# Waits for the residual tile and the output bias in the attention pass of the fused decoder

A Trainium2 kernel in raw Bass, reviewed for correctness before it was run.

## The reference

~~~python
import numpy as np
import jax
import jax.numpy as jnp
def _softmax(x, axis=-1):
    return jax.nn.softmax(x, axis=axis)
def _gelu(x):
    return jax.nn.gelu(x, approximate=True)
def _silu(x):
    return jax.nn.silu(x)
def _sigmoid(x):
    return jax.nn.sigmoid(x)
def _layernorm(x, axis=-1, eps=1e-05):
    m = jnp.mean(x, axis=axis, keepdims=True)
    v = jnp.var(x, axis=axis, keepdims=True)
    return (x - m) / jnp.sqrt(v + eps)
def _scatter_add(tgt, idx, src, axis=0):
    return tgt.at[idx].add(src)
def _segment_sum(src, seg, n):
    return jax.ops.segment_sum(src, seg, n)
kernel_name = 'mk_decoder_preln_d1_seqx_r2_0d7545'
def setup_inputs(seed: int=0):
    np.random.seed(seed)
    _w = jnp.asarray
    def _rec_inputs():
        import jax
        import jax.numpy as jnp
        _rk = jax.random.key(seed)
        x = -0.0003929 + 0.9999 * jax.random.normal(jax.random.fold_in(_rk, 1), (16, 256, 512), jnp.float32)
        _lenS = 256 - jax.random.randint(jax.random.fold_in(_rk, 7), (16,), 0, max(1, 256 // 4) + 1, jnp.int32)
        _lenS2 = 256 - jax.random.randint(jax.random.fold_in(_rk, 8), (16,), 0, max(1, 256 // 4) + 1, jnp.int32)
        _ctx_1024P = jax.random.normal(jax.random.fold_in(_rk, 11), (16, 16, 512), jnp.float32)
        _ctx_1024c = jax.random.dirichlet(jax.random.fold_in(_rk, 511), 0.3 * jnp.ones((16,), jnp.float32), (16, 256))
        _ctx_1024t = jnp.einsum('bsk,bkd->bsd', _ctx_1024c, _ctx_1024P)
        _ctx_1024t = _ctx_1024t * jax.lax.rsqrt(jnp.mean(jnp.square(_ctx_1024t)) + 1e-12) * 0.953939
        ctx_1024 = 2.81802e-05 + 1.00001 * (_ctx_1024t + 0.3 * jax.random.normal(jax.random.fold_in(_rk, 611), (16, 256, 512), jnp.float32))
        fside_BxSxS2_0 = 0.000173663 + 1.0001 * jax.random.normal(jax.random.fold_in(_rk, 12), (16, 256, 256), jnp.float32)
        return (x, ctx_1024, fside_BxSxS2_0)
    x, ctx_1024, fside_BxSxS2_0 = _rec_inputs()
    def _L0_attn_setup():
        import math
        import jax, jax.numpy as jnp
        import numpy as np
        N, T, C = (4, 1024, 512)
        H, HS = (16, 64)
        LAYER_ID, N_LAYERS = (1, 12)
        _EPS = math.exp(-LAYER_ID / N_LAYERS)
        EPS_R = _EPS / 2.0
        EPS_K = _EPS + 0.3 * LAYER_ID / (N_LAYERS - 1)
        EPS_V = _EPS
        def _time_interp(x, eps):
            Tn = x.shape[1]
            curr = jnp.pad(x, ((0, 0), (1, 0), (0, 0)))[:, :Tn]
            prev = jnp.pad(x, ((0, 0), (0, 1), (0, 0)))[:, 1:]
            return eps * curr + (1.0 - eps) * prev
        key = jax.random.key(seed)
        ks = jax.random.split(key, 9)
        s = 1.0 / math.sqrt(C)
        return {'x': jax.random.normal(ks[0], (N, T, C), dtype=jnp.float32), 'Wr': jax.random.normal(ks[1], (H * HS, C), dtype=jnp.float32) * s, 'br': jax.random.normal(ks[2], (H * HS,), dtype=jnp.float32) * 0.01, 'Wk': jax.random.normal(ks[3], (H * HS, C), dtype=jnp.float32) * s, 'bk': jax.random.normal(ks[4], (H * HS,), dtype=jnp.float32) * 0.01, 'Wv': jax.random.normal(ks[5], (H * HS, C), dtype=jnp.float32) * s, 'bv': jax.random.normal(ks[6], (H * HS,), dtype=jnp.float32) * 0.01, 'Wo': jax.random.normal(ks[7], (C, H * HS), dtype=jnp.float32) * s, 'bo': jax.random.normal(ks[8], (C,), dtype=jnp.float32) * 0.01, 'time_decay': jnp.full((H * HS,), 0.1, dtype=jnp.float32), 'U': jnp.full((H * HS,), 0.1, dtype=jnp.float32)}
    _L0_attn_all = _L0_attn_setup()
    _L0_attn_in = {k: v for k, v in _L0_attn_all.items() if k in ('Wr', 'br', 'Wk', 'bk', 'Wv', 'bv', 'Wo', 'bo', 'time_decay', 'U')}
    del _L0_attn_all
    def _L0_xattn_setup():
        import jax, jax.numpy as jnp
        import numpy as np
        B, N, D = (8, 1024, 512)
        NUM_HEADS = 16
        D_HEAD = D // NUM_HEADS
        key = jax.random.key(seed)
        ks = jax.random.split(key, 12)
        s = 1.0 / np.sqrt(D)
        return {'query': jax.random.normal(ks[0], (B, N, D), jnp.float32), 'key': jax.random.normal(ks[1], (B, N, D), jnp.float32), 'value': jax.random.normal(ks[2], (B, N, D), jnp.float32), 'score_matrix': jax.random.normal(ks[3], (B, N, N), jnp.float32), 'Wq': jax.random.normal(ks[4], (D, D), jnp.float32) * s, 'bq': jnp.zeros((D,), jnp.float32), 'Wk': jax.random.normal(ks[5], (D, D), jnp.float32) * s, 'bk': jnp.zeros((D,), jnp.float32), 'Wv': jax.random.normal(ks[6], (D, D), jnp.float32) * s, 'bv': jnp.zeros((D,), jnp.float32), 'Wo': jax.random.normal(ks[7], (D, D), jnp.float32) * s, 'bo': jnp.zeros((D,), jnp.float32)}
    _L0_xattn_all = _L0_xattn_setup()
    _L0_xattn_in = {k: v for k, v in _L0_xattn_all.items() if k in ('Wq', 'bq', 'Wk', 'bk', 'Wv', 'bv', 'Wo', 'bo')}
    del _L0_xattn_all
    def _L0_ffn_setup():
        import jax, jax.numpy as jnp
        import numpy as np
        DIM = 512
        def _reference_tuple_inner(x, W_r, W_k, W_v, mu_r, mu_k):
            B, T, C = x.shape
            x_prev = jnp.concatenate([jnp.zeros((B, 1, C), x.dtype), x[:, :-1, :]], axis=1)
            xr = mu_r * x + (1.0 - mu_r) * x_prev
            xk = mu_k * x + (1.0 - mu_k) * x_prev
            r = jax.nn.sigmoid(jnp.einsum('btc,dc->btd', xr, W_r))
            k = jnp.einsum('btc,dc->btd', xk, W_k)
            k_act = jnp.square(jax.nn.relu(k))
            out = r * jnp.einsum('btc,dc->btd', k_act, W_v)
            new_state = x[:, -1, :]
            return (out, new_state)
        key = jax.random.key(seed)
        ks = jax.random.split(key, 6)
        B, T, C = (8, 1024, DIM)
        x = jax.random.normal(ks[0], (B, T, C), dtype=jnp.float32)
        s = 1.0 / np.sqrt(C)
        W_r = jax.random.uniform(ks[1], (C, C), jnp.float32, -s, s)
        W_k = jax.random.uniform(ks[2], (C, C), jnp.float32, -s, s)
        W_v = jax.random.uniform(ks[3], (C, C), jnp.float32, -s, s)
        mu_r = jax.random.uniform(ks[4], (C,), jnp.float32)
        mu_k = jax.random.uniform(ks[5], (C,), jnp.float32)
        return {'x': x, 'W_r': W_r, 'W_k': W_k, 'W_v': W_v, 'mu_r': mu_r, 'mu_k': mu_k}
    _L0_ffn_all = _L0_ffn_setup()
    _L0_ffn_in = {k: v for k, v in _L0_ffn_all.items() if k in ('W_r', 'W_k', 'W_v', 'mu_r', 'mu_k')}
    del _L0_ffn_all
    return {'x': x, 'ctx_1024': ctx_1024, 'fside_BxSxS2_0': fside_BxSxS2_0, 'L0_attn_Wr': _L0_attn_in['Wr'], 'L0_attn_br': _L0_attn_in['br'], 'L0_attn_Wk': _L0_attn_in['Wk'], 'L0_attn_bk': _L0_attn_in['bk'], 'L0_attn_Wv': _L0_attn_in['Wv'], 'L0_attn_bv': _L0_attn_in['bv'], 'L0_attn_Wo': _L0_attn_in['Wo'], 'L0_attn_bo': _L0_attn_in['bo'], 'L0_attn_time_decay': _L0_attn_in['time_decay'], 'L0_attn_U': _L0_attn_in['U'], 'L0_xattn_Wq': _L0_xattn_in['Wq'], 'L0_xattn_bq': _L0_xattn_in['bq'], 'L0_xattn_Wk': _L0_xattn_in['Wk'], 'L0_xattn_bk': _L0_xattn_in['bk'], 'L0_xattn_Wv': _L0_xattn_in['Wv'], 'L0_xattn_bv': _L0_xattn_in['bv'], 'L0_xattn_Wo': _L0_xattn_in['Wo'], 'L0_xattn_bo': _L0_xattn_in['bo'], 'L0_ffn_W_r': _L0_ffn_in['W_r'], 'L0_ffn_W_k': _L0_ffn_in['W_k'], 'L0_ffn_W_v': _L0_ffn_in['W_v'], 'L0_ffn_mu_r': _L0_ffn_in['mu_r'], 'L0_ffn_mu_k': _L0_ffn_in['mu_k']}
def reference(x, ctx_1024, fside_BxSxS2_0, L0_attn_Wr, L0_attn_br, L0_attn_Wk, L0_attn_bk, L0_attn_Wv, L0_attn_bv, L0_attn_Wo, L0_attn_bo, L0_attn_time_decay, L0_attn_U, L0_xattn_Wq, L0_xattn_bq, L0_xattn_Wk, L0_xattn_bk, L0_xattn_Wv, L0_xattn_bv, L0_xattn_Wo, L0_xattn_bo, L0_ffn_W_r, L0_ffn_W_k, L0_ffn_W_v, L0_ffn_mu_r, L0_ffn_mu_k):
    import jax
    import jax.numpy as jnp
    def _L0_attn_ref(x, Wr, br, Wk, bk, Wv, bv, Wo, bo, time_decay, U):
        import math
        import jax, jax.numpy as jnp
        import numpy as np
        N, T, C = (4, 1024, 512)
        H, HS = (16, 64)
        LAYER_ID, N_LAYERS = (1, 12)
        _EPS = math.exp(-LAYER_ID / N_LAYERS)
        EPS_R = _EPS / 2.0
        EPS_K = _EPS + 0.3 * LAYER_ID / (N_LAYERS - 1)
        EPS_V = _EPS
        def _time_interp(x, eps):
            Tn = x.shape[1]
            curr = jnp.pad(x, ((0, 0), (1, 0), (0, 0)))[:, :Tn]
            prev = jnp.pad(x, ((0, 0), (0, 1), (0, 0)))[:, 1:]
            return eps * curr + (1.0 - eps) * prev
        n, t, c = x.shape
        R = (_time_interp(x, EPS_R) @ Wr.T + br).reshape(n, t, H, HS)
        K = (_time_interp(x, EPS_K) @ Wk.T + bk).reshape(n, t, H, HS)
        V = (_time_interp(x, EPS_V) @ Wv.T + bv).reshape(n, t, H, HS)
        w = jax.nn.relu(time_decay).reshape(1, 1, H, HS)
        t_rem = (t - jnp.arange(1, t + 1, dtype=x.dtype)).reshape(1, t, 1, 1)
        W = -w * t_rem
        e = jnp.exp(jnp.clip(W + K, -20.0, 10.0))
        past_attention = jnp.cumsum(e * V, axis=1)
        past_energy = jnp.cumsum(e, axis=1)
        shift = lambda a: jnp.pad(a, ((0, 0), (1, 0), (0, 0), (0, 0)))[:, :t]
        eu = jnp.exp(jnp.clip(U.reshape(1, 1, H, HS) + K, -20.0, 10.0))
        A = shift(past_attention) + eu * V
        B = shift(past_energy) + eu
        WKV = A / B
        out = (jax.nn.sigmoid(R) * WKV).reshape(n, t, -1) @ Wo.T + bo
        return out
    def _L0_xattn_ref(query, key, value, score_matrix, Wq, bq, Wk, bk, Wv, bv, Wo, bo):
        import jax, jax.numpy as jnp
        import numpy as np
        B, N, D = (8, 1024, 512)
        NUM_HEADS = 16
        D_HEAD = D // NUM_HEADS
        Q = jnp.einsum('bnd,ed->bne', query, Wq) + bq
        K = jnp.einsum('bnd,ed->bne', key, Wk) + bk
        V = jnp.einsum('bnd,ed->bne', value, Wv) + bv
        scores = (jnp.einsum('bqd,bkd->bqk', Q, K) + score_matrix) / jnp.sqrt(jnp.asarray(D_HEAD, jnp.float32))
        weights = jax.nn.softmax(scores, axis=-1)
        out = jnp.einsum('bqk,bkd->bqd', weights, V)
        return jnp.einsum('bnd,ed->bne', out, Wo) + bo
    def _L0_ffn_ref(x, W_r, W_k, W_v, mu_r, mu_k):
        import jax, jax.numpy as jnp
        import numpy as np
        DIM = 512
        def _reference_tuple_inner(x, W_r, W_k, W_v, mu_r, mu_k):
            B, T, C = x.shape
            x_prev = jnp.concatenate([jnp.zeros((B, 1, C), x.dtype), x[:, :-1, :]], axis=1)
            xr = mu_r * x + (1.0 - mu_r) * x_prev
            xk = mu_k * x + (1.0 - mu_k) * x_prev
            r = jax.nn.sigmoid(jnp.einsum('btc,dc->btd', xr, W_r))
            k = jnp.einsum('btc,dc->btd', xk, W_k)
            k_act = jnp.square(jax.nn.relu(k))
            out = r * jnp.einsum('btc,dc->btd', k_act, W_v)
            new_state = x[:, -1, :]
            return (out, new_state)
        return _reference_tuple_inner(x, W_r, W_k, W_v, mu_r, mu_k)[0]
    x = x + _L0_attn_ref(_layernorm(x, axis=-1), L0_attn_Wr, L0_attn_br, L0_attn_Wk, L0_attn_bk, L0_attn_Wv, L0_attn_bv, L0_attn_Wo, L0_attn_bo, L0_attn_time_decay, L0_attn_U)
    x = x + _L0_xattn_ref(_layernorm(x, axis=-1), ctx_1024, ctx_1024, fside_BxSxS2_0, L0_xattn_Wq, L0_xattn_bq, L0_xattn_Wk, L0_xattn_bk, L0_xattn_Wv, L0_xattn_bv, L0_xattn_Wo, L0_xattn_bo)
    x = x + _L0_ffn_ref(_layernorm(x, axis=-1), L0_ffn_W_r, L0_ffn_W_k, L0_ffn_W_v, L0_ffn_mu_r, L0_ffn_mu_k)
    return x
_drawn_inputs = setup_inputs
def setup_inputs(seed=0):
    import zlib
    import numpy as np
    out = dict(_drawn_inputs(seed))
    spreads = {'L0_attn_time_decay': (0.10000000149011612, 0.2),
     'L0_attn_U': (0.10000000149011612, 0.6),
     'L0_xattn_bq': (0.0, 0.1),
     'L0_xattn_bk': (0.0, 0.8),
     'L0_xattn_bv': (0.0, 0.1),
     'L0_xattn_bo': (0.0, 0.1)}
    factors = {'L0_attn_br': 8.0,
     'L0_attn_bk': 8.0,
     'L0_attn_bv': 8.0,
     'L0_attn_bo': 6.124,
     'L0_ffn_W_r': 4.365,
     'L0_ffn_mu_r': 8.0}
    for name, (base, spread) in spreads.items():
        noise = np.random.default_rng([zlib.crc32(name.encode()), seed]).standard_normal(out[name].shape)
        drawn = base * np.exp(spread * noise) if base else spread * noise
        out[name] = jnp.asarray(drawn.astype(out[name].dtype))
    for name, factor in factors.items():
        out[name] = (out[name] * factor).astype(out[name].dtype)
    return out
~~~

## The kernel before

This version failed with a data race:

~~~text
RaceCondition: Single-core race (core 0)
READ(xres) without proper synchronization with prior op WRITE(xres) that updates a_res_in to 48, but this READ only waited on a_res_in >= 32. The prior op is SDMA packets on HWDGE queue of SP (qSPDynamicHW) engines 0,1,2,3,4,5,6,7,8,9,10,11,12,13,14,15 (#45 on engine 0).
Prior Instruction I-176 :  SP DMACopy out=[dt.float32@xres_set:[[2048, 128], [512, 4], [1, 512]], R64[SP_bcreg0_lo:SP_bcreg0_hi]] in=[dt.float32@in_x_set:R[SP_tmp_174][[512, 128], [65536, 4], [1, 512]], R64[SP_bcreg0_lo:SP_bcreg0_hi]] queue=qSPDynamicHW mode=Copy oob_is_err=True cce_op=AluOpType.bypass single_packet=False ant_dge_precooked=True  update:S[a_res_in]+=16
Current Instruction I-5041 :  PL TensorTensor wait:S[a_res_in]>=R[Pool_tmp_5038] out=[dt.float32@xres_set:[[2048, 128], [1, 512]]] in=[dt.float32@xres_set:[[2048, 128], [1, 512]], dt.float32@a_bo_set:[[512, 128], [1, 512]]] op=AluOpType.add 
~~~

Parts that the change does not touch are left out, as marked.

~~~python
import math
from contextlib import ExitStack
import concourse.bass as bass
from concourse import mybir
F32 = mybir.dt.float32
F32R = mybir.dt.float32r
ALU = mybir.AluOpType
ACT = mybir.ActivationFunctionType
AX = mybir.AxisListType
P = 128
B, T, C = 16, 256, 512
BT = 2
NT = B // BT
N = BT * T
SUB = N // P
KC = C // P
H = 1024
HC = H // P
LN_EPS = 1e-5
EPS = math.exp(-1.0 / 12.0)
MIX = {"k": EPS + 0.3 / 11.0, "v": EPS, "r": EPS / 2.0}
CLIP_LO, CLIP_HI = math.exp(-20.0), math.exp(10.0)
SIG_CAP = 2.0 ** 60
LN_SHIFT = 21
TABLES = "natural_log_exp_and_others"
LAG = 2
# ... lines 27 to 66 left out
class Shared:
    def __init__(self, nc, ctx):
        def sb(name, shape):
            return ctx.enter_context(nc.sbuf_tensor(name, shape, F32))
# ... lines 71 to 80 left out
        self.ffn_turned, self.xt_left, self.diffed, self.r_mixed, self.r_high, self.r_rest, self.margin = (
            ctx.enter_context(nc.semaphore(n)) for n in ("ffn_turned", "xt_left", "diffed", "r_mixed", "r_high",
                                                         "r_rest", "margin"))
        self.r_split, self.r_proj, self.ffn_stats = (
            ctx.enter_context(nc.semaphore(n)) for n in ("r_split", "r_proj", "ffn_stats"))
# ... lines 86 to 92 left out
        self.x1_stored, self.x2_stored = (ctx.enter_context(nc.semaphore(n)) for n in ("x1_stored", "x2_stored"))
        self.bank = [ctx.enter_context(nc.psum_tensor(f"bank{j}", [P, N], F32)) for j in range(8)]
        self.bias_folded = ctx.enter_context(nc.semaphore("bias_folded"))
        self.fold_hi = {m: self.slot(f"b_{m}_hi", F32R, j) for m, j in (("wq", 12), ("wk", 13), ("wv", 10), ("wo", 11))}
        self.fold_lo = {m: self.slot(f"b_{m}_lo", F32R, 2 * j) for j, m in enumerate(("wq", "wk", "wv", "wo"))}
        self.fold_high, self.wq_rest, self.wk_rest, self.fold_done, self.bias_left = (
            ctx.enter_context(nc.semaphore(n)) for n in ("fold_high", "wq_rest", "wk_rest", "fold_done", "bias_left"))
# ... lines 100 to 104 left out
        self.bias_in = ctx.enter_context(nc.semaphore("bias_in"))
        self.fold_in = ctx.enter_context(nc.semaphore("fold_in"))
        self.x1_in = ctx.enter_context(nc.semaphore("x1_in"))
        self.ffn_in = ctx.enter_context(nc.semaphore("ffn_in"))
        self.x2_in = ctx.enter_context(nc.semaphore("x2_in"))
# ... lines 110 to 112 left out
def attention_pass(nc, sh, x, w_kvr, wo_t, cols, bo_b, trem, scanmask, ident, x1, cross):
    with ExitStack() as ctx:
        def sb(name, shape, dt=F32):
            return ctx.enter_context(nc.sbuf_tensor("a_" + name, shape, dt))
        def sem(name):
            return ctx.enter_context(nc.semaphore("a_" + name))
        WM = "kvr"
# ... lines 120 to 145 left out
        def turn_bank(i, k):
            return acc[k] if is_first(i) else work
        consts_in, x_in, res_in, stored = sem("consts_in"), sem("x_in"), sem("res_in"), sh.x1_stored
        x0_in = [sem(f"x0_in{s}") for s in range(SUB)]
        chunks_in = [sem(f"chunks_in{j}") for j in range(4)]
# ... lines 151 to 168 left out
        NCONST = 4
        AHEAD = 2
        LAST = NT * HC
# ... lines 172 to 192 left out
        def _(sp):
# ... lines 194 to 198 left out
            for n in range(4 * HC):
                sp.dma_start(raw(n), piece(n)[0]).then_inc(chunks_in[group(n // 4)], 16)
            sp.dma_start(bo_sb[:, :], bo_b).then_inc(res_in, 16)
            sp.dma_start(xres[:, :, :], tile_of(x, 0)).then_inc(res_in, 16)
            sp.wait_ge(turned, KC)
            sp.dma_start(xin[:, :, :], tile_of(x, 1)).then_inc(x_in, 16)
            with sp.Fori(1, NT - 1) as i:
# ... lines 206 to 209 left out
                sp.wait_ge(stored, i * 16)
                sp.dma_start(xres[:, :, :], tile_of(x, i)).then_inc(res_in, 16)
            for i in (NT - 1, NT):
                sp.wait_ge(res_done, i * SUB)
                sp.dma_start(tile_of(x1, i - 1), xres[:, :, :]).then_inc(stored, 16)
                if i < NT:
                    sp.wait_ge(stored, i * 16)
                    sp.dma_start(xres[:, :, :], tile_of(x, i)).then_inc(res_in, 16)
                    for m in WM:
                        sp.wait_ge(proj[m], i * HC + KC)
# ... lines 220 to 412 left out
            in_pairs(act, body)
            first_reciprocal(LAST - 1)
            act.wait_ge(sh.fold_in, 16 * 4)
            for e in range(KC):
                fold_split_high(e, "wq", "wk")
            y_high(LAST - 1, HC - 1)
            act.wait_ge(proj["r"], LAST)
            for e in range(KC):
                fold_split_high(e, "wv", "wo")
        @block.vector
        def _(dve):
            ve = nc.vector
            def split_rest(n):
                dve.wait_ge(whi_done, n + 1)
                ve.tensor_tensor(piece(n)[2], raw(n), piece(n)[1].bitcast(F32),
                                 ALU.subtract).then_inc(wlo_done["kvro"[n % 4]], 1)
            def xt_rest(i, par, k):
                wait(dve, xhi_done, i * KC + k + 1)
                ve.tensor_tensor(xt_lo[par][:, k, :], turn_bank(i, k)[:, :], xt_hi[par][:, k, :].bitcast(F32),
                                 ALU.subtract).then_inc(xlo_done, 1)
            def mix(m, g):
                dve.wait_ge(left[m], g + 1)
                ve.scalar_tensor_tensor(out=ps[m][:, :, 0:T - 1], in0=ps[m][:, :, 1:T], scalar=1.0 - MIX[m],
                                        in1=u3[:, :, 0:T - 1], op0=ALU.mult, op1=ALU.add).then_inc(mixed[m], 1)
            def decayed(g, c):
                dve.wait_ge(eu_exp, g + 1)
                ve.scalar_tensor_tensor(out=ee3[:, :, 1:],
                                        in0=trem_sb[:, :].unsqueeze(1).to_broadcast([P, BT, T]),
                                        scalar=negw[:, c:c + 1], in1=ps["k"][:, :, :],
                                        op0=ALU.mult, op1=ALU.add).then_inc(arg_done, 1)
            def clip(g):
                ve.tensor_scalar(eu[:, :, :], eu[:, :, :], CLIP_LO, CLIP_HI, ALU.max, ALU.min).then_inc(eu_clip, 1)
                dve.wait_ge(e_exp, g + 1)
                ve.tensor_scalar(ee3[:, :, 1:], ee3[:, :, 1:], CLIP_LO, CLIP_HI, ALU.max, ALU.min).then_inc(e_clip, 1)
            def scan_e(g):
                dve.wait_ge(e_clip, g + 1)
                ve.tensor_tensor_scan(ss[:, :], mask_sb[:, :], ee[:, :], 0.0, ALU.mult, ALU.add).then_inc(s_scan, 1)
            def weigh_own(g, c):
                dve.wait_ge(edge_v, g + 1)
                wait(dve, a_done, g)
                ve.scalar_tensor_tensor(out=euv[:, :, :], in0=ps["v"][:, :, :], scalar=col[:, 2, c:c + 1],
                                        in1=eu[:, :, :], op0=ALU.add, op1=ALU.mult).then_inc(euv_done, 1)
            def weigh(g, c):
                dve.wait_ge(s_scan, g + 1)
                ve.scalar_tensor_tensor(out=ee3[:, :, 1:], in0=ps["v"][:, :, :], scalar=col[:, 2, c:c + 1],
                                        in1=ee3[:, :, 1:], op0=ALU.add, op1=ALU.mult).then_inc(ev_done, 1)
            def scan_ev(g):
                dve.wait_ge(ev_done, g + 1)
                ve.tensor_tensor_scan(sv[:, :], mask_sb[:, :], ee[:, :], 0.0, ALU.mult, ALU.add).then_inc(sv_scan, 1)
            def denominator(g):
                dve.wait_ge(t_done, g + 1)
                dve.wait_ge(b_done, g + 1)
                ve.scalar_tensor_tensor(out=ss3[:, :, 0:T], in0=ps["r"][:, :, :], scalar=SIG_CAP,
                                        in1=ss3[:, :, 0:T], op0=ALU.min, op1=ALU.mult).then_inc(d_done, 1)
            def quotient(g):
                dve.wait_ge(rc_done, g + 1)
                dve.wait_ge(a_done, g + 1)
                ve.tensor_tensor(sv3[:, :, 0:T], work3[:, :, :], sv3[:, :, 0:T], ALU.mult).then_inc(q_done, 1)
                ve.tensor_tensor(work3[:, :, :], work3[:, :, :], ss3[:, :, 0:T], ALU.mult).then_inc(rd_done, 1)
            def refine(g):
                dve.wait_ge(rd_done, g + 1)
                dve.wait_ge(q_done, g + 1)
                wait(dve, ylo_done, g)
                ve.scalar_tensor_tensor(out=yy[:, :, :], in0=work3[:, :, :], scalar=2.0, in1=sv3[:, :, 0:T],
                                        op0=ALU.subtract, op1=ALU.mult).then_inc(y_done, 1)
            def statistics(i, s):
                if is_first(i):
                    dve.wait_ge(x0_in[s], 16)
                elif s == 0:
                    dve.wait_ge(x_in, i * 16)
                ve.bn_stats(stats[:, s, :], xin[:, s, :]).then_inc(st_done, 1)
            def aggregate(i):
                for s in range(SUB):
                    ve.bn_aggr(mv[:, s, :], stats[:, s, :]).then_inc(mv_done, 1)
            def residual(i, subs):
                if 0 in subs:
                    wait(dve, wo_done, i * HC + HC)
                    wait(dve, bo_added, i + 1)
                for s in subs:
                    ve.tensor_tensor(xres[:, s, :], xres[:, s, :], acc[s][:, :], ALU.subtract).then_inc(res_done, 1)
            ve.memset(u3[:, :, 0:1], 0.0).then_inc(setup, 1)
            ve.memset(ee3[:, :, 0:1], 0.0)
            for s in range(SUB):
                statistics(0, s)
            dve.wait_ge(st_done, SUB)
            aggregate(0)
            dve.wait_ge(consts_in, 16 * NCONST)
            ve.tensor_scalar(nbr[:, :], col[:, 0, :], -1.0, None, ALU.mult).then_inc(setup, 1)
            ve.tensor_tensor(buk[:, :], col[:, 1, :], col[:, 4, :], ALU.add).then_inc(setup, 1)
            ve.tensor_scalar(negw[:, :], col[:, 3, :], 0.0, -1.0, ALU.max, ALU.mult).then_inc(setup, 1)
            split_rest(0)
            for k in range(KC):
                xt_rest(0, 0, k)
            split_rest(4)
            dve.wait_ge(setup, 4)
            def wide_biases():
                dve.wait_ge(sh.bias_in, 32)
                dve.wait_ge(proj["v"], (NT - 1) * HC + KC)
                for j, b in enumerate((1, 2, 0)):
                    ve.tensor_copy(sh.bwide[:, j, :].rearrange("p (k r) -> p k r", k=KC),
                                   sh.bcol[:, b, :].unsqueeze(2).to_broadcast([P, KC, P])
                                   ).then_inc(bwide_done, 1)
                ve.tensor_tensor_reduce(out=sh.bwide[:, 3, C - KC:], in0=sh.bcol[:, 0, :],
                                        in1=sh.bcol[:, 1, :], scale=1.0, scalar=0.0, op0=ALU.mult,
                                        op1=ALU.add, accum_out=sh.bqk[:, 0:1]).then_inc(dots_done, 1)
                dve.wait_ge(dots_done, 1)
                ve.tensor_copy(sh.bwide[:, 3, 0:P], sh.bqk[:, 0:1].to_broadcast([P, P])
                               ).then_inc(bwide_done, 1)
            def body(i, par):
                for c in range(HC):
                    g = i * HC + c
                    back = c > 0 or not is_first(i)
                    ahead = not is_last(i)
                    if c == 1 and ahead:
                        dve.wait_ge(st_done, (i + 1) * SUB + SUB)
                    mix("k", g)
                    if c == 1 and ahead:
                        aggregate(i + 1)
                    if back:
                        quotient(g - 1)
                    decayed(g, c)
                    if back:
                        refine(g - 1)
                    mix("v", g)
                    clip(g)
                    scan_e(g)
                    weigh_own(g, c)
                    mix("r", g)
                    weigh(g, c)
                    scan_ev(g)
                    if 3 <= c < 3 + KC and ahead:
                        xt_rest(i + 1, 1 - par, c - 3)
                    denominator(g)
                    if is_first(i) and c < HC - AHEAD:
                        split_rest(4 * (c + AHEAD))
                    if c == 0 and ahead:
                        for s in range(SUB):
                            statistics(i + 1, s)
                    if c == 1 and not is_first(i):
                        residual(i - 1, range(SUB))
                    if is_last(i) and c == HC - 2:
                        wide_biases()
            def fold_split_rest(m, e):
                dve.wait_ge(sh.fold_high, 2 * KC * (m == "wv") + 2 * e + 1)
                ve.tensor_tensor(sh.fold_lo[m][:, e, :], sh.fold_raw[m][:, e, :], sh.fold_hi[m][:, e, :].bitcast(F32),
                                 ALU.subtract).then_inc(sh.wq_rest, 1)
            in_pairs(dve, body)
            dve.wait_ge(sh.bias_folded, 1)
            for c in range(KC):
                dve.wait_ge(dots_done, c + 1)
                ve.tensor_tensor_reduce(out=sh.bwide[:, 3, P:2 * P], in0=sh.bank[0][:, c * P:(c + 1) * P],
                                        in1=id_sb[:, :], scale=1.0, scalar=0.0, op0=ALU.mult, op1=ALU.add,
                                        accum_out=sh.qb[:, c:c + 1]).then_inc(dots_done, 1)
            dve.wait_ge(sh.bias_folded, 2)
            ve.tensor_copy(sh.rk_row[:, :], sh.bank[1][:, :]).then_inc(sh.bias_left, 1)
            quotient(LAST - 1)
            refine(LAST - 1)
            fold_split_rest("wq", 0)
            dve.wait_ge(sh.bias_folded, 3)
            ve.tensor_copy(sh.bqk[:, :], sh.bank[0][:, 0:1]).then_inc(sh.bias_left, 1)
            dve.wait_ge(sh.bias_folded, 4)
            ve.tensor_tensor(sh.out_row[:, :], sh.out_row[:, :], sh.bank[2][:, :], ALU.add).then_inc(sh.bias_left, 1)
            for e in range(1, KC):
                fold_split_rest("wq", e)
            for e in range(2):
                fold_split_rest("wv", e)
            residual(NT - 1, range(SUB))
            for e in range(2, KC):
                fold_split_rest("wv", e)
        @block.gpsimd
        def _(pool):
            gp = nc.gpsimd
            def rstd_of(i):
                wait(pool, mv_done, i * SUB + SUB)
                wait(pool, normed, i * SUB)
                gp.tensor_tensor(rstd[:, :], mv[:, :, 1], eps[:, :], ALU.add).then_inc(veps_done, 1)
                gp.tensor_scalar(nmr[:, :], mv[:, :, 0], -1.0, None, ALU.mult).then_inc(nmean_done, 1)
                pool.wait_ge(veps_done, i + 1)
                gp.tensor_tensor(rstd[:, :], rstd[:, :], half[:, :], ALU.pow).then_inc(rstd_made, 1)
                pool.wait_ge(nmean_done, i + 1)
                pool.wait_ge(rstd_made, i + 1)
                gp.tensor_tensor(nmr[:, :], nmr[:, :], rstd[:, :], ALU.mult).then_inc(rstd_done, 1)
            def split_rest(n):
                pool.wait_ge(whi_done, n + 1)
                gp.tensor_tensor(piece(n)[2], raw(n), piece(n)[1].bitcast(F32),
                                 ALU.subtract).then_inc(wlo_done["kvro"[n % 4]], 1)
            def below(g):
                pool.wait_ge(eu_clip, g + 1)
                pool.wait_ge(s_scan, g + 1)
                gp.tensor_tensor(ss3[:, :, 0:T], ss3[:, :, 0:T], eu[:, :, :], ALU.add).then_inc(b_done, 1)
            def above(g):
                pool.wait_ge(euv_done, g + 1)
                pool.wait_ge(sv_scan, g + 1)
                gp.tensor_tensor(sv3[:, :, 0:T], sv3[:, :, 0:T], euv[:, :, :], ALU.add).then_inc(a_done, 1)
            def y_rest(g, c):
                pool.wait_ge(yhi_done, g + 1)
                gp.tensor_tensor(y_lo[:, c % 2, :], flat(yy), y_hi[:, c % 2, :].bitcast(F32),
                                 ALU.subtract).then_inc(ylo_done, 1)
            def add_bias(i, subs):
                if 0 in subs:
                    pool.wait_ge(res_in, i * 16 + 16)
                for s in subs:
                    last = gp.tensor_tensor(xres[:, s, :], xres[:, s, :], bo_sb[:, :], ALU.add)
                if SUB - 1 in subs:
                    last.then_inc(bo_added, 1)
            gp.memset(half[:, :], -0.5).then_inc(consts_set, 1)
            gp.memset(shift[:, :], -LN_SHIFT * math.log(2.0)).then_inc(consts_set, 1)
            gp.memset(eps[:, :], LN_EPS).then_inc(consts_set, 1)
            pool.wait_ge(consts_set, 3)
            rstd_of(0)
            for n in range(1, 4 * AHEAD):
                if n % 4:
                    split_rest(n)
            def body(i, par):
                for c in range(HC):
                    g = i * HC + c
                    if c == 1 and not is_last(i):
                        rstd_of(i + 1)
                    below(g)
                    above(g)
                    if c > 0 or not is_first(i):
                        y_rest(g - 1, (c - 1) % HC)
                    if is_first(i) and c < HC - AHEAD:
                        for m in range(1, 4):
                            split_rest(4 * (c + AHEAD) + m)
                    if c >= HC - SUB and not is_first(i):
                        add_bias(i, (c - HC + SUB,))
                if is_first(i):
                    add_bias(i, range(SUB))
            def fold_split_rest(m, e):
                pool.wait_ge(sh.fold_high, 2 * KC * (m == "wo") + 2 * e + 2)
                gp.tensor_tensor(sh.fold_lo[m][:, e, :], sh.fold_raw[m][:, e, :], sh.fold_hi[m][:, e, :].bitcast(F32),
                                 ALU.subtract).then_inc(sh.wk_rest, 1)
            in_pairs(pool, body)
            pool.wait_ge(sh.bias_folded, 1)
            fold_split_rest("wk", 0)
            y_rest(LAST - 1, HC - 1)
            for e in range(1, KC):
                fold_split_rest("wk", e)
            pool.wait_ge(sh.bias_folded, 4)
            for e in range(KC):
                fold_split_rest("wo", e)
def cross_pass(nc, sh, x1, ctx_in, ctx_t, fside, x2, ffn):
    with ExitStack() as ctx:
        def sb(name, shape, dt=F32):
            return ctx.enter_context(nc.sbuf_tensor("b_" + name, shape, dt))
        def sem(name):
            return ctx.enter_context(nc.semaphore("b_" + name))
        SCALE = 1.0 / math.sqrt(32.0)
        m_hi, m_lo, l_hi, l_lo, xt_hi, xt_lo = (
            sh.slot("b_" + n, F32R, j) for n, j in (("m_hi", 1), ("m_lo", 3), ("l_hi", 5), ("l_lo", 7),
                                                    ("xt_hi", 10), ("xt_lo", 11)))
        ct, cx = sh.slot("b_ct", F32, 8), sh.slot("b_cx", F32, 9)
        out_row, id_sb, xin, xres, stats, mv, rstd, half, eps = (
            sh.out_row, sh.id_sb, sh.xin, sh.xres, sh.stats, sh.mv, sh.rstd, sh.half, sh.eps)
        qb, rk_row, bqk = sh.qb, sh.rk_row, sh.bqk
        row_product = sb("row_product", [P, C])
        q_hi, q_lo = sh.slot("b_q_hi", F32R, 12), sh.slot("b_q_lo", F32R, 13)
        ct_hi, ct_lo = sb("ct_hi", [P, KC, N], F32R), sb("ct_lo", [P, KC, N], F32R)
        cx_hi, cx_lo = sb("cx_hi", [P, SUB, C], F32R), sb("cx_lo", [P, SUB, C], F32R)
        fs, pr = sb("fs", [P, SUB, T]), sb("pr", [P, SUB, T])
        pt_hi, pt_lo = sb("pt_hi", [P, BT, 2 * T], F32R), sb("pt_lo", [P, BT, 2 * T], F32R)
        pc_hi, pc_lo = sb("pc_hi", [P, KC, N], F32R), sb("pc_lo", [P, KC, N], F32R)
        rq_next, rq, mx, nb, rowsum, rinv = (sb(n, [P, SUB]) for n in ("rq_next", "rq", "mx", "nb", "rowsum",
                                                                      "rinv"))
        bank, acc = sh.bank[:4], sh.bank[4:]
        x_in, res_in, cx_in, ct_in, fs_in = (sem(n) for n in ("x_in", "res_in", "cx_in", "ct_in", "fs_in"))
        stored = sh.x2_stored
        fold_done, fold_left = sh.fold_done, sem("fold_left")
        turned, q_proj, sc_done, pt_done, pc_done, out_done = (
            sem(n) for n in ("turned", "q_proj", "sc_done", "pt_done", "pc_done", "out_done"))
        xhi_done, qhi_done, exp_done, pthi_done, pchi_done, cxhi_done, cthi_done, mlhi_done = (
            sem(n) for n in ("xhi_done", "qhi_done", "exp_done", "pthi_done", "pchi_done", "cxhi_done", "cthi_done",
                             "mlhi_done"))
        xlo_done, qlo_done, sc_left, mx_done, nb_done, rinv_done, ptlo_done, pclo_done, res_done = (
            sem(n) for n in ("xlo_done", "qlo_done", "sc_left", "mx_done", "nb_done", "rinv_done", "ptlo_done",
                             "pclo_done", "res_done"))
        st_done, mv_done, normed, rq_made, rq_moved = (
            sem(n) for n in ("st_done", "mv_done", "normed", "rq_made", "rq_moved"))
        veps_done, rstd_done, bo_added, cxlo_done, ctlo_done = (
            sem(n) for n in ("veps_done", "rstd_done", "bo_added", "cxlo_done", "ctlo_done"))
        fwhi_done = sem("fwhi_done")
        def is_second(i):
            return isinstance(i, int) and i == 1
        def turn_bank(i, k):
            return acc[k] if is_second(i) else bank[2 + k % 2]
        def ct_view(i):
            sel = ctx_t[i:i + 1] if isinstance(i, int) else ctx_t[bass.ds(i, 1)]
            return sel.rearrange("o p k n -> p (o k) n")
        def fs_view(i):
            return tile_of(fside, i)
        def ffn_slots(m):
            return sh.ffn_hi[m], sh.ffn_raw[m], sh.ffn_lo[m]
        NFOLD = 2 * KC
        TAIL = 2
        block = ctx.enter_context(nc.Block())
        @block.sync
        def _(sp):
            sp.dma_start(ct[:, :, :], ct_view(0)).then_inc(ct_in, 16)
            sp.dma_start(fs[:, :, :], fs_view(0)).then_inc(fs_in, 16)
            sp.dma_start(cx[:, :, :], tile_of(ctx_in, 0)).then_inc(cx_in, 16)
            sp.wait_ge(sh.x1_stored, 16 * NT)
            sp.dma_start(xres[:, :, :], tile_of(x1, 0)).then_inc(res_in, 16)
            sp.wait_ge(turned, KC)
            sp.wait_ge(rq_made, SUB)
            sp.dma_start(xin[:, :, :], tile_of(x1, 1)).then_inc(x_in, 16)
            sp.wait_ge(turned, 2 * KC)
            sp.wait_ge(rq_made, 2 * SUB)
            sp.dma_start(xin[:, :, :], tile_of(x1, 2)).then_inc(x_in, 16)
            sp.wait_ge(ctlo_done, KC)
            sp.dma_start(ct[:, :, :], ct_view(1)).then_inc(ct_in, 16)
            sp.wait_ge(fold_left, NFOLD)
            for m in "rkv":
                sp.dma_start(sh.ffn_raw[m][:, :, :], ffn[m]).then_inc(sh.ffn_in, 16)
            sp.dma_start(sh.mu_sb[:, :, :], ffn["mu"]).then_inc(sh.ffn_in, 16)
            def body(i):
                more = not is_last(i)
                if more:
                    sp.wait_ge(cxlo_done, (i + 1) * SUB)
                    sp.dma_start(cx[:, :, :], tile_of(ctx_in, i + 1)).then_inc(cx_in, 16)
                    sp.wait_ge(sc_left, i * SUB + SUB)
                    sp.dma_start(fs[:, :, :], fs_view(i + 1)).then_inc(fs_in, 16)
                if not isinstance(i, int) or i <= NT - 3:
                    sp.wait_ge(ctlo_done, (i + 2) * KC)
                    sp.dma_start(ct[:, :, :], ct_view(i + 2)).then_inc(ct_in, 16)
                    sp.wait_ge(rq_made, i * SUB + 3 * SUB)
                    sp.wait_ge(turned, i * KC + 3 * KC)
                    if isinstance(i, int) and i == NT - 3:
                        sp.dma_start(xin[:, :, :], tile_of(x2, 0)).then_inc(sh.x2_in, 16)
                    else:
                        sp.dma_start(xin[:, :, :], tile_of(x1, i + 3)).then_inc(x_in, 16)
                if is_last(i):
                    sp.wait_ge(sh.ffn_turned, KC)
                    sp.dma_start(xin[:, :, :], tile_of(x2, 1)).then_inc(sh.x2_in, 16)
                sp.wait_ge(res_done, i * SUB + SUB)
                sp.dma_start(tile_of(x2, i), xres[:, :, :]).then_inc(stored, 16)
                if more:
                    sp.wait_ge(stored, i * 16 + 16)
                    sp.dma_start(xres[:, :, :], tile_of(x1, i + 1)).then_inc(res_in, 16)
            over_tiles(sp, body, 3)
        @block.tensor
        def _(pe):
            te = nc.tensor
            def cut(a, k, j):
                return a[:, k, j * P:(j + 1) * P]
            def turn(i, k):
                wait(pe, normed, i * SUB + SUB)
                if is_second(i):
                    pe.wait_ge(fold_left, KC + k + 1)
                elif k >= 2:
                    wait(pe, xlo_done, i * KC + k - 1)
                elif not is_first(i):
                    wait(pe, ptlo_done, (i - 2) * BT + k + 1)
                    wait(pe, xlo_done, (i - 1) * KC + k + 3)
                for s in range(SUB):
                    last = te.transpose(turn_bank(i, k)[:, s * P:(s + 1) * P], xin[:, s, k * P:(k + 1) * P],
                                        id_sb[:, :])
                last.then_inc(turned, 1)
            def receptance_ffn(s):
                pe.wait_ge(sh.r_rest, KC)
                pe.wait_ge(sh.r_split, KC)
                three(te, bank[s][:, :],
                      [((cut(sh.mr_hi, k, s), cut(sh.mr_lo, k, s)), (sh.ffn_hi["r"][:, k, :], sh.ffn_lo["r"][:, k, :]))
                       for k in range(KC)]).then_inc(sh.r_proj, 1)
            def turn_ffn(k):
                pe.wait_ge(normed, NT * SUB + SUB)
                if k < 2:
                    pe.wait_ge(ptlo_done, NT * BT - 1 + k)
                else:
                    pe.wait_ge(sh.xt_left, k - 1)
                for s in range(SUB):
                    last = te.transpose(bank[2 + k % 2][:, s * P:(s + 1) * P], xin[:, s, k * P:(k + 1) * P],
                                        id_sb[:, :])
                last.then_inc(sh.ffn_turned, 1)
            def query(i, c):
                early = isinstance(i, int) and i < 2
                def split(k):
                    pe.wait_ge(xlo_done, i * KC + k + 1)
                if c == 0 and not early:
                    wait(pe, xlo_done, i * KC + KC)
                if c >= 2:
                    wait(pe, qlo_done, i * KC + c - 1)
                elif not is_first(i):
                    wait(pe, sc_left, (i - 1) * SUB + c + 1)
                else:
                    wait(pe, fold_left, KC)
                three(te, bank[c % 2][:, :],
                      [((cut(m_hi, k, c), cut(m_lo, k, c)), (xt_hi[:, k, :], xt_lo[:, k, :]))
                       for k in range(KC)], split if c == 0 and early else None).then_inc(q_proj, 1)
            def scores(i, s):
                def split(k):
                    if k in (0, KC - 1):
                        pe.wait_ge(qlo_done, KC if k else KC - 1)
                b = s // 2
                if s == 0:
                    if not is_first(i):
                        wait(pe, qlo_done, i * KC + KC)
                    wait(pe, ctlo_done, i * KC + KC)
                if s < 2:
                    wait(pe, pclo_done, (i - 1) * KC + 3 + s)
                elif not is_first(i) and not is_last(i):
# ... lines 814 to 1163 left out
        def _(pool):
# ... lines 1165 to 1185 left out
            def add_bias(i):
                wait(pool, res_in, i * 16 + 16)
                for s in range(SUB):
                    last = gp.tensor_tensor(xres[:, s, :], xres[:, s, :], out_row[:, :], ALU.add)
# ... lines 1190 to 1216 left out
def ffn_pass(nc, sh, x2, x3):
    with ExitStack() as ctx:
        def sb(name, shape, dt=F32):
            return ctx.enter_context(nc.sbuf_tensor("c_" + name, shape, dt))
        def sem(name):
            return ctx.enter_context(nc.semaphore("c_" + name))
        WM = "rkv"
# ... lines 1224 to 1233 left out
        bank, acc = sh.bank[:4], sh.bank[4:]
        x_in, res_in, stored = sh.x2_in, sem("res_in"), sem("stored")
        turned, r_proj, k_proj, v_done = sh.ffn_turned, sh.r_proj, sem("k_proj"), sem("v_done")
        xt_left = sh.xt_left
# ... lines 1238 to 1247 left out
        TAIL = 2
        block = ctx.enter_context(nc.Block())
        @block.sync
        def _(sp):
            sp.wait_ge(sh.x2_stored, 16 * NT)
            sp.dma_start(xres[:, :, :], tile_of(x2, 0)).then_inc(res_in, 16)
            def body(i):
                if not isinstance(i, int) or i < NT - TAIL:
# ... lines 1256 to 1265 left out
                else:
                    sp.wait_ge(res_done, i * SUB + SUB)
                    sp.dma_start(tile_of(x3, i), xres[:, :, :]).then_inc(stored, 16)
                    sp.wait_ge(stored, i * 16 + 16)
                    sp.dma_start(xres[:, :, :], tile_of(x2, i + 1)).then_inc(res_in, 16)
            over_tiles(sp, body, TAIL)
        @block.tensor
# ... lines 1273 to 1382 left out
        def _(dve):
# ... lines 1384 to 1462 left out
            over_tiles(dve, body, TAIL)
            dve.wait_ge(res_in, NT * 16)
            for s in (1, 3):
                dve.wait_ge(gated, (NT - 1) * SUB + s + 1)
                ve.tensor_tensor(xres[:, s, :], xres[:, s, :], grec[:, s, :], ALU.add).then_inc(odd_res, 1)
        @block.gpsimd
        def _(pool):
# ... lines 1470 to 1485 left out
            def add(i, subs=range(SUB)):
                wait(pool, res_in, i * 16 + 16)
                for s in subs:
                    wait(pool, gated, i * SUB + s + 1)
# ... lines 1490 to 1505 left out
def decoder(nc, a, out):
    x1 = nc.dram_tensor("x_after_attention", (B, T, C), F32, kind="Internal").ap()
    x2 = nc.dram_tensor("x_after_cross", (B, T, C), F32, kind="Internal").ap()
# ... lines 1509 to 1549 left out
def kernel(**inputs):
# ... lines 1551 to 1554 left out
    for name, a in layouts(inputs).items():
        arrays[f"in_{name}"] = a
        args[name] = nc.dram_tensor(f"in_{name}", a.shape, mybir.dt.from_np(a.dtype), kind="ExternalInput").ap()
    out = nc.dram_tensor("out_x", (B, T, C), F32, kind="ExternalOutput").ap()
# ... lines 1559 to 1562 left out
~~~

## The change

The attention pass loads the output bias `bo_sb` and the residual tiles `xres` on the SP queue and counts both on the semaphore `res_in`. GpSimd adds the bias to each residual tile, VectorE then subtracts the PSUM result, and SP stores the tile to `x1` before it loads the next one. The bias load takes the first 16 counts, so the threshold for tile `i` in `add_bias` is set to `i * 16 + 32`. Tile 0 then waits for both loads, and each later tile waits for its own residual load.

~~~diff
--- before.py
+++ after.py
@@ -609,9 +609,9 @@
                 gp.tensor_tensor(y_lo[:, c % 2, :], flat(yy), y_hi[:, c % 2, :].bitcast(F32),
                                  ALU.subtract).then_inc(ylo_done, 1)
             def add_bias(i, subs):
                 if 0 in subs:
-                    pool.wait_ge(res_in, i * 16 + 16)
+                    pool.wait_ge(res_in, i * 16 + 32)
                 for s in subs:
                     last = gp.tensor_tensor(xres[:, s, :], xres[:, s, :], bo_sb[:, :], ALU.add)
                 if SUB - 1 in subs:
                     last.then_inc(bo_added, 1)
~~~

## The check

The check is the build for the chip, then a run in the instruction-level simulator with its race detector on. The run must end, and the outputs must be finite and agree with the reference within bounds. The ways it can end:

A. it passes
B. a data race: two accesses to the same memory (SBUF, PSUM or DRAM) that nothing orders, a PSUM bank conflict among them
C. a semaphore race: a wait that different increments can meet, or an increment or clear that is not ordered with a wait and can change what the wait sees
D. deadlock or hang: instructions wait on each other for ever, whether the build finds the cycle, the simulator stops, or the run times out
E. NaN or inf turns up in an output or on the way
F. wrong values: finite, but they differ from the reference by more than the check allows
G. a read of memory that was never written or still holds another tile's data, or an access out of bounds
H. the build refuses the kernel: no space, an operand or instruction that the hardware rules do not allow, or a check of the builder such as low-precision accumulation
I. the chip stops the program with an error

## The review, before the run

**Count of `res_in` (highest risk).** Two increments come before any loop: `sp.dma_start(bo_sb[:, :], bo_b).then_inc(res_in, 16)` gives 16, and the `xres` load of tile 0 gives 32. Each later tile adds 16 through `sp.dma_start(xres[:, :, :], tile_of(x, i)).then_inc(res_in, 16)`, for i = 1 to 6 in the `Fori` and i = 7 in the unrolled tail. After tile i is loaded the count is 16·i + 32, which is the new threshold. Tile 1 needs 48, the value the race message gives for the write. Tile 7 needs 144, and the total is 16 + 8·16 = 144, so the last wait can be met.

**Two loads in flight on one semaphore.** The bias load and the tile 0 load can overlap. The DMA page of the Trainium skill warns that mixed completions can fill an intermediate count. A wait for 32 needs all of both loads. The third increment cannot come early, because the load of tile 1 follows `stored`, which follows `res_done`, which follows `bo_added` of tile 0. From then on only one `res_in` load is in flight at a time. No visible code waits for 16 on this semaphore.

**`bo_sb`.** It is written once and read only in `add_bias` in the code shown. The first reader waits for 32, and later readers follow on the same engine.

**`xres` reuse.** SP waits `res_done` ≥ 16-tile-order counts `i * SUB`, stores tile i-1, waits `stored` ≥ `i * 16`, then loads tile i. GpSimd adds behind the new wait. VectorE waits `bo_added` ≥ i + 1 and `wo_done`. Write, add, subtract, store and reload form a closed chain.

**Waits in the loop form.** For i > 0 `add_bias` is called with one sub-tile at a time, c = 4 to 7. Only sub-tile 0 waits, and the next three follow in program order on GpSimd. `last.then_inc(bo_added, 1)` fires only with sub-tile 3, once per tile.

**Deadlock from the stricter wait.** GpSimd now blocks at c = 4 of tile i until that tile has landed. Just before, `below(g)` at c = 4 waits for VectorE's scan of c = 4. VectorE has by then passed `residual(i - 1, range(SUB))` at the end of c = 1, so `res_done` is on its way without further GpSimd work. Only the store and the reload remain on SP. The four lines hidden at the head of the SP loop must hold the `xin` load and the store. The packet number 45 in the message fits 4 `x0` loads, 4 constants, 32 chunks, bias, tile 0, two `xin` loads and one store ahead of it. The `xin` load would wait for transposes made during tile i-1. No cycle appears. Tile 0 waits on loads issued without any wait.

**Why tile 0 was not reported before.** Its old wait for 16 was too low as well. `rstd_of(1)` depends on `x_in`, whose load is issued later on the same queue, and that probably ordered it in the detector's view. The new wait covers tile 0 directly.

**Other passes.** The cross and FFN passes make their own `res_in` with `sem("res_in")` under other prefixes. Each counts only residual tiles, so `i * 16 + 16` and `NT * 16` remain right there.

**Shapes, space, numerics.** None of them changes. The operands are the same `[128, 512]` fp32 SBUF tiles, and GpSimd touches no PSUM here.

**Least trust.** The stretch after attention tile 1 deserves least trust: the old run stopped there, so the shown failure gives no evidence about the fold, cross and FFN stages, much of whose code is hidden.

Chances: A 0.87, B 0.05, C 0.01, D 0.02, E 0.01, F 0.02, G 0.01, H 0.005, I 0.005.

Forecast: A.

## The result

The version passed the check. It also gave the right result on a Trainium2 chip.

## Why

**What the earlier try shows.** With `pool.wait_ge(res_in, i * 16 + 16)` the race detector stopped at the bias add. The read of `xres` had waited on `a_res_in >= 32`, while the DMA that wrote the tile raises the count to 48. The only change since is the threshold `i * 16 + 32`, and this version passed. The pair of runs therefore decides the cause.

**The count.** Two loads on `res_in` come before any loop. `sp.dma_start(bo_sb[:, :], bo_b).then_inc(res_in, 16)` brings 16, and the load of tile 0 brings 32. `sp.Fori(1, NT - 1)` loads tiles 1 to 6, and the unrolled tail loads tile 7. Landing tile i therefore completes the count 16·i + 32. The 48 in the message is tile 1, for which the old threshold gave 32. That value had been reached once the bias and tile 0 were in, so the old wait could be met by the previous tile's load. The new wait for tile 7 is 144, and the total supplied is 16 + 8·16 = 144.

**Bias and tile 0 in flight together.** Both loads raise the same semaphore and nothing separates them. A wait for 32 needs every increment of both. The load of tile 1 cannot contribute early. It sits behind `sp.wait_ge(stored, i * 16)`, which needs the store of tile 0. The store of tile 0 and its wait are among the omitted lines; if it has the tail's form, `sp.wait_ge(res_done, i * SUB)`, it needs the bias add and the subtraction of tile 0 to have finished.

**The life of `xres`.** GpSimd adds the bias after the load. `last.then_inc(bo_added, 1)` comes with sub-tile 3, and VectorE waits `bo_added` at `i + 1` before it subtracts. The visible tail of SP waits `res_done`, stores, waits `stored`, then reloads. VectorE has no `res_in` wait of its own in this pass, so one threshold on GpSimd protects both engines.

**No deadlock from the higher value.** For a tile after the first, `add_bias` starts at c = 4, after `below(g)`, which waits for VectorE's scan of that same c. In VectorE's program `residual(i - 1, range(SUB))` stands at c = 1, earlier than that scan. The previous tile's subtraction has therefore been issued before GpSimd waits, and SP's store and reload remain, with whatever the omitted head of the SP loop waits for.

**Small slips that would break it (not run).** With `i * 16 + 48`, `add_bias` of tile 0 would wait for the load of tile 1. That load waits for the store of tile 0, and the store waits for `residual(0, …)`, which waits for `bo_added` from that same `add_bias`: a deadlock. Moving the bias load to its own semaphore while keeping `+ 32` would starve the waits in the same way.

**What is not settled.** The old threshold for tile 0 was 16, also too low, yet the detector named tile 1. The code offers a candidate for an ordering path. `rstd_of(1)` stands before `add_bias` of tile 0 in GpSimd's program and depends on `x_in`, and the `xin` load follows the tile 0 load on SP. No run shows whether the detector used this path. The packet number #45 agrees with a count that includes omitted lines, so it supports the reading but does not prove it.

## On a chip

A simulator pass leaves open how the 16 DMA engines interleave the bias load and the tile 0 load on one semaphore. The DMA page of the Trainium skill says a partial count does not tell which bytes have landed; the code waits for the full sum of both, so this does not matter here. The stated chip run with the right result agrees, though one run does not cover every timing.

## The review in hindsight

The forecast was right. The deciding step was the count: "After tile i is loaded the count is 16·i + 32, which is the new threshold", tied to the 48 in the race message and closed at the far end with "the total is 16 + 8·16 = 144". That ruled out both a wait still too low and a wait for more than is ever supplied.

The second useful step was to test the stricter wait for a cycle, by placing `residual(i - 1, range(SUB))` at c = 1 ahead of the scan that GpSimd needs at c = 4.

One sentence is garbled: "SP waits `res_done` ≥ 16-tile-order counts `i * SUB`". It should say that SP waits for `res_done` to reach `i * SUB` before it stores tile i-1. The conclusion drawn from it holds. The explanation of why tile 0 was not reported was rightly hedged with "probably"; no run settles it.

## What to carry to other kernels

When a one-time load issued ahead of a stream of loads shares its semaphore, every threshold of the stream must include its increment; write out the count after each load and compare it with each wait, first and last trip included. A threshold that is one load's increment too low can be met by earlier loads, so the wait does not order the current one. After raising a threshold, check that the total supplied reaches the last wait, and that the increment now awaited does not depend on what the waiter issues after that wait. Check also whether a later load on the same semaphore can be in flight while an earlier threshold is awaited, because its partial counts can fill that threshold.
